# A change to a kernel

A Trainium2 kernel in raw Bass. Each change is traced through the code before it is run; then its result is given, and at the end why.

## The inputs

From the reference program:

~~~python
kernel_name = 'mk_xattn_ffn_d1_seqx_r8_ee8f6a'
~~~

The reference program's inputs, by name, type and shape:

~~~text
x: float32 [4, 256, 128]
ctx_1024: float32 [4, 256, 128]
L0_xattn_Wq: float32 [128, 128]
L0_xattn_bq: float32 [128]
L0_xattn_Wk: float32 [128, 128]
L0_xattn_bk: float32 [128]
L0_xattn_Wv: float32 [128, 128]
L0_xattn_bv: float32 [128]
L0_xattn_Er: float32 [256, 8]
L0_ffn_gate: float32 [128, 8]
L0_ffn_W1: float32 [8, 128, 256]
L0_ffn_b1: float32 [8, 256]
L0_ffn_W2: float32 [8, 256, 128]
L0_ffn_b2: float32 [8, 128]
~~~

## The kernel

This version passes the check below. Parts that the changes do not touch are left out, as marked.

~~~python
from contextlib import ExitStack
import numpy as np
from concourse import mybir
F32 = mybir.dt.float32
BF16 = mybir.dt.bfloat16
ALU = mybir.AluOpType
ACT = mybir.ActivationFunctionType
AX = mybir.AxisListType
B, S, D, H, DH = 4, 256, 128, 16, 8
E, HID = 8, 256
P = 128
TILES = B * S // P
ROWS = 8
GROUPS = 4
BLOCK = ROWS * GROUPS
BLOCKS = B * S // BLOCK
PER_BATCH = S // BLOCK
PER_TILE = P // BLOCK
CHUNKS = 2 * E
K_ROWS = ROWS * DH + ROWS
ER_W = S + BLOCK
MASKED = -1e30
EPS = 1e-5
SCALE = float(DH) ** -0.5
TIE = 1.2e-38
HT_BUFS = 3
def shape_constants():
    part = np.arange(P)
    row_mask = (part[:, None] % ROWS == np.arange(ROWS)).astype(np.float32)
    head_mask = (part[:, None] // DH == np.arange(H)).astype(np.float32)
    mask_rows = (np.arange(ROWS)[:, None] == np.tile(np.arange(ROWS), H)).astype(np.float32)
    mask_er = np.where(np.arange(ER_W)[None, :] - np.arange(ROWS)[:, None] >= S, MASKED, 0.0).astype(np.float32)
    i, j = np.meshgrid(np.arange(E), np.arange(E), indexing="ij")
    tie = np.broadcast_to(np.where(j < i, TIE, 0.0).astype(np.float32).reshape(1, E * E), (P, E * E))
    wide = np.concatenate([np.eye(P, dtype=np.float32), row_mask, head_mask, tie], axis=1)
    return {"const_wide": np.ascontiguousarray(wide), "const_rows": mask_rows, "const_er": mask_er}
MIXED = [0, 7, 1, 6, 2, 5, 3, 4]
ORDER = [(b, k) for b in range(B) for k in MIXED]
TILE_OF = [2 * b + k // PER_TILE for b, k in ORDER]
FIRST_BLOCK = [TILE_OF.index(u) for u in range(TILES)]
LAST_BLOCK = [max(n for n in range(BLOCKS) if TILE_OF[n] == u) for u in range(TILES)]
JOBS = [[2 * b, 2 * b + 1] for b in range(B)]
def units_of(n):
    keys = BLOCK * (ORDER[n][1] + 1)
    return [(c, c * P, min(P, keys - c * P)) for c in range((keys + P - 1) // P)]
LAG = 1
FFN_AFTER = [8 * b + 11 + 2 * LAG for b in range(B - 2)]
UNITS_BEFORE = [0]
for _n in range(BLOCKS):
    UNITS_BEFORE.append(UNITS_BEFORE[-1] + len(units_of(_n)))
KV, LN_T, Q, Q_T, ROWS_0, ROWS_1, ROWS_2, ROWS_3 = range(8)
VALUES_T, LN2_T, GATE, GATE_T = range(4)
VW = 32
WARM = (12, 1, 3, 3, 7, 0, 2)
PREP_AT = [[(n // PER_BATCH + 1, n % PER_BATCH)] if n // PER_BATCH + 1 < B else [] for n in range(BLOCKS)]
VALUES_AT = {PER_BATCH * (_u // 2) + PER_BATCH - 1 + _u % 2 + LAG: _u for _u in range(TILES - 2)}
TILE_AT = [[] for n in range(BLOCKS)]
for _j in range(B - 1):
    for _i, _job_step in enumerate([(_j, VALUES_T, 2 * _j), (_j, VALUES_T, 2 * _j + 1), (_j, LN2_T, None),
                                    (_j, GATE, None), (_j, GATE_T, None)]):
        TILE_AT[PER_BATCH * (_j + 1) + LAG + _i].append(_job_step)
def tile_count(j, step, u=None):
    before = sum(len(tiles) + 3 for tiles in JOBS[:j])
    return before + (JOBS[j].index(u) + 1 if step == VALUES_T else len(JOBS[j]) + step)
def build(nc, t):
    ctx = ExitStack()
    with ctx:
        def sb(name, shape, dt=F32):
            return ctx.enter_context(nc.sbuf_tensor(name, shape, dt))
        def ps(name, shape, dt=F32):
            return ctx.enter_context(nc.psum_tensor(name, shape, dt))
        def sem(name):
            return ctx.enter_context(nc.semaphore(name))
        x_sb = sb("x_sb", [P, TILES, D])
        ctxT = sb("ctxT", [D, B * S])
        wqT = sb("wqT", [D, D])
        wkT = sb("wkT", [D, D])
        wvT = sb("wvT", [D, D])
        bq_all = sb("bq_all", [P, D])
        bq_scaled = sb("bq_scaled", [P, D])
        bv_all = sb("bv_all", [P, D])
        bk_col = sb("bk_col", [D, 1])
        er_shift = sb("er_shift", [K_ROWS, ER_W])
        wide = sb("wide", [P, P + ROWS + H + E * E])
        ident = wide[:, 0:P]
        row_mask = wide[:, P:P + ROWS]
        head_mask = wide[:, P + ROWS:P + ROWS + H]
        tie_tri = wide[:, P + ROWS + H:].rearrange("p (i j) -> p i j", i=E)
        w1 = sb("w1", [D, E, HID])
        w2 = sb("w2", [P, CHUNKS, D])
# ... lines 91 to 100 left out
        kT = sb("kT", [D, B, S])
# ... lines 102 to 140 left out
        tile_ps = ps("tile_ps", [P, 512])
        prep_ps = ps("prep_ps", [P, 512])
        h_ps = [sc[0][:, 2 * i:2 * i + 2, :] for i in range(2)]
        o_ps = [sc[1][:, 2 * i, :].rearrange("p (s d) -> p s d", d=D) for i in range(2)]
        def prep_bank(b, step):
            if b:
                return prep_ps
            return {KV: tile_ps, LN_T: prep_ps, Q: pt[0], Q_T: pt[1],
                    ROWS_0: sc[1][:, 0:2, :].rearrange("p g n -> p (g n)"),
                    ROWS_1: sc[1][:, 2:4, :].rearrange("p g n -> p (g n)"),
                    ROWS_2: tile_ps, ROWS_3: pt[1]}[step]
        x_loaded = sem("x_loaded")
        rest_loaded = sem("rest_loaded")
        const_loaded = sem("const_loaded")
        er_loaded = sem("er_loaded")
        mask_loaded = sem("mask_loaded")
        wq_loaded = sem("wq_loaded")
        kv_loaded = sem("kv_loaded")
        bias_loaded = sem("bias_loaded")
        ffn_loaded = sem("ffn_loaded")
        stored = sem("stored")
        zeroed = sem("zeroed")
        filled = sem("filled")
        bq_ready = sem("bq_ready")
        var_ready = sem("var_ready")
        rstd_ready = sem("rstd_ready")
        xn_ready = sem("xn_ready")
        prep_done = sem("prep_done")
        prep_copied = sem("prep_copied")
        rows_copied = sem("rows_copied")
        expanded0 = sem("expanded0")
        expanded = sem("expanded")
        odd_copied = sem("odd_copied")
        heads0_ready = sem("heads0_ready")
        heads_ready = sem("heads_ready")
        scores_done = sem("scores_done")
        max_ready = sem("max_ready")
        exp_done = sem("exp_done")
        turned = sem("turned")
# ... lines 180 to 198 left out
        block = ctx.enter_context(nc.Block())
        @block.sync
        def _(sp):
            x_in = t["x"].rearrange("b (s p) d -> p (b s) d", p=P)
            out = t["out"].rearrange("b (s p) d -> p (b s) d", p=P)
            sp.dma_start(x_sb[:, 0:2, :], x_in[:, 0:2, :]).then_inc(x_loaded, 16)
            sp.dma_start(ctxT[:, 0:S], t["ctxT"][:, 0:S]).then_inc(kv_loaded, 16)
            sp.dma_start(wqT[:, :], t["wqT"]).then_inc(wq_loaded, 16)
            sp.dma_start(er_shift[0:ROWS * DH, :], t["er_rows"]).then_inc(er_loaded, 16)
            sp.dma_start(er_shift[ROWS * DH:K_ROWS, :], t["const_er"]).then_inc(er_loaded, 16)
            sp.dma_start(x_sb[:, 2:TILES, :], x_in[:, 2:TILES, :]).then_inc(rest_loaded, 16)
            sp.dma_start(ctxT[:, S:B * S], t["ctxT"][:, S:B * S]).then_inc(rest_loaded, 16)
            sp.dma_start(w1[:, :, :], t["w1"].rearrange("e d h -> d e h")).then_inc(ffn_loaded, 16)
            sp.dma_start(w2[:, :, :], t["w2"].rearrange("e (c p) d -> p (e c) d", p=P)).then_inc(ffn_loaded, 16)
            sp.dma_start(b1_col[:, :], t["b1T"]).then_inc(ffn_loaded, 16)
            sp.dma_start(b2_sb[:, :], t["b2"]).then_inc(ffn_loaded, 16)
            sp.dma_start(gate_sb[:, :], t["gate"]).then_inc(ffn_loaded, 16)
            for b in range(B):
                sp.wait_ge(added, E * (b + 1))
                sp.dma_start(out[:, 2 * b:2 * b + 2, :], x1[:, 2 * b:2 * b + 2, :]).then_inc(stored, 16)
            sp.wait_ge(stored, 16 * B)
        @block.gpsimd
        def _(pool):
            pool.memset(zeros[:, :], 0.0).then_inc(zeroed, 1)
            pool.memset(minus_half[:, :], -0.5).then_inc(filled, 1)
            pool.memset(v_one[:, :, :, DH:DH + 1], 1.0).then_inc(filled, 1)
            pool.memset(v_one[:, :, :, DH + 1:VW], 0.0).then_inc(filled, 1)
            pool.wait_ge(filled, 3)
            pool.wait_ge(var_ready, 1)
            pool.tensor_tensor(rstd[:, 0:2], var_eps[:, 0:2], minus_half[:, 0:2], ALU.pow).then_inc(rstd_ready, 1)
            pool.memset(probsT[:, 0, :, :], 0.0).then_inc(filled, 1)
            pool.memset(probsT[:, 2, :, :], 0.0).then_inc(filled, 1)
            def expand(u):
                s = u % 2
                if s == 0 or u == 1:
                    pool.wait_ge(prep_copied, 4 * (u // 2) + Q + 1)
                if u >= 2:
                    pool.wait_ge(prep_done, 8 * (u // 2 - 1) + (ROWS_1 if s == 0 else ROWS_3) + 1)
                pool.tensor_tensor(
                    q_expand[:, s, :, :].rearrange("p h (r d) -> p h r d", r=ROWS),
                    q_sb[:, s, :].rearrange("p (h d) -> p h d", h=H).unsqueeze(2).to_broadcast([P, H, ROWS, DH]),
                    row_mask.unsqueeze(1).unsqueeze(3).to_broadcast([P, H, ROWS, DH]),
                    ALU.mult).then_inc(expanded, 1)
            def heads(b, s):
                pool.wait_ge(prep_copied, 4 * b + Q_T + 1)
                pool.tensor_tensor(
                    q_heads[:, b % 2, s, :, :, :],
                    qT[:, s, :].rearrange("p (g r) -> p g r", r=ROWS).unsqueeze(2).to_broadcast([P, P // ROWS, H, ROWS]),
                    head_mask.unsqueeze(1).unsqueeze(3).to_broadcast([P, P // ROWS, H, ROWS]),
                    ALU.mult).then_inc(heads_ready, 1)
            def power(j):
                pool.wait_ge(var2_ready, j + 1)
                w = len(JOBS[j])
                pool.tensor_tensor(rstd2[:, 0:w], var_eps2[:, 0:w], minus_half[:, 0:w], ALU.pow
                                   ).then_inc(rstd2_ready, 1)
            pool.wait_ge(const_loaded, 16)
            expand(1)
            heads(0, 1)
            pool.wait_ge(var_ready, 2)
            pool.tensor_tensor(rstd[:, 2:TILES], var_eps[:, 2:TILES], minus_half[:, 2:TILES], ALU.pow
                               ).then_inc(rstd_ready, 1)
            for b in range(1, B):
                expand(2 * b)
                if b >= 2:
                    power(b - 2)
                heads(b, 0)
                expand(2 * b + 1)
                heads(b, 1)
            power(B - 2)
            power(B - 1)
        @block.tensor
        def _(pe):
            def prep(b, step):
                out_ps = prep_bank(b, step)
                if step == KV:
                    pe.wait_ge(kv_loaded, 48)
                    if b > 1:
                        pe.wait_ge(rows_copied, 4 * b)
                    if b > 0:
                        pe.wait_ge(rest_loaded, 32)
                    pe.matmul(out_ps[:, 0:S], wkT[:, :], ctxT[:, b * S:(b + 1) * S], start=True, stop=True)
                    for s in range(2):
                        out = out_ps[:, S + s * P:S + (s + 1) * P]
                        mm = pe.matmul(out, ctxT[:, b * S + s * P:b * S + (s + 1) * P], wvT[:, :],
                                       start=True, stop=True)
                elif step == LN_T:
                    if b > 0:
                        pe.wait_ge(prep_copied, 4 * b + LN_T)
                    else:
                        pe.wait_ge(const_loaded, 16)
                    pe.wait_ge(xn_ready, 2 * b + 2)
                    for s in range(2):
                        mm = pe.transpose(out_ps[:, s * P:(s + 1) * P], xn[:, 2 * b + s, :], ident)
                elif step == Q:
                    pe.wait_ge(prep_copied, 4 * b + Q)
                    pe.wait_ge(wq_loaded, 16)
                    for s in range(2):
                        out = out_ps[:, s * P:(s + 1) * P]
                        mm = pe.matmul(out, xnT[:, s * P:(s + 1) * P], wqT[:, :], start=True, stop=True)
                elif step == Q_T:
                    pe.wait_ge(prep_copied, 4 * b + Q_T)
                    for s in range(2):
                        mm = pe.transpose(out_ps[:, s * P:(s + 1) * P], q_sb[:, s, :], ident)
                else:
                    i = step - ROWS_0
                    s = i // 2
                    if b > 0 and i > 0:
                        pe.wait_ge(rows_copied, 4 * b + i)
                    else:
                        pe.wait_ge(prep_copied, 4 * b + (KV + 1 if i else 4))
                    if b == 0 and s == 0:
                        pe.wait_ge(expanded0, 1)
                    else:
                        pe.wait_ge(expanded, 2 * b + s)
                    for j in range(4):
                        h = 8 * (i % 2) + 2 * j
                        pair = q_expand[:, s, h:h + 2, :].rearrange("p h c -> p (h c)")
                        mm = pe.transpose(out_ps[:, j * P:(j + 1) * P], pair, ident)
                mm.then_inc(prep_done, 1)
            def scores(n):
                b, k = ORDER[n]
                s = k // PER_TILE
                if n == FIRST_BLOCK[2 * b + s]:
                    pe.wait_ge(rows_copied, 4 * b + 2 * s + 2)
                    pe.wait_ge(prep_copied, 4 * b + KV + 1)
                    if n == 0:
                        pe.wait_ge(odd_copied, 2)
                        pe.wait_ge(heads0_ready, 1)
                    else:
                        pe.wait_ge(heads_ready, 2 * b + s)
                if n == 1:
                    pe.wait_ge(heads0_ready, 2)
                if n == 0:
                    pe.wait_ge(er_loaded, 32)
                    pe.wait_ge(mask_loaded, 16)
                if n >= 2:
                    pe.wait_ge(exp_done, n - 1)
                if n - 1 in FFN_AFTER:
                    pe.wait_ge(relu_done, E * (FFN_AFTER.index(n - 1) + 1))
                if n - 2 in FFN_AFTER:
                    pe.wait_ge(added, E * (FFN_AFTER.index(n - 2) + 1))
                keys = BLOCK * (k + 1)
                for g in range(GROUPS):
                    row0 = BLOCK * k + ROWS * g
                    seen = row0 + ROWS
                    group = (row0 - P * s) // ROWS
                    pe.matmul(sc[n % 2][:, g, 0:keys],
                              q_rows[:, b % 2, s, group, :, :].rearrange("p h r -> p (h r)"),
                              er_shift[:, S - 1 - row0:S - 1 - row0 + keys],
                              start=True, stop=False, skip_group_check=True)
                    mm = pe.matmul(sc[n % 2][:, g, 0:seen],
                                   q_heads[:, b % 2, s, group, :, :].rearrange("p h r -> p (h r)"),
                                   kT[:, b, 0:seen], start=False, stop=True, skip_group_check=True)
                mm.then_inc(scores_done, 1)
            def turn(n):
                pe.wait_ge(exp_done, n + 1)
                for c, key0, keys in units_of(n):
                    unit = UNITS_BEFORE[n] + c
                    if unit >= 2:
                        pe.wait_ge(turned_copied, unit - 1)
                    elif unit == 1:
                        pe.wait_ge(rows_copied, 4)
                    for g in range(GROUPS):
                        mm = pe.transpose(pt[unit % 2][0:keys, g * P:(g + 1) * P],
                                          probs[:, n % 3, g, key0:key0 + keys], ident)
                    mm.then_inc(turned, 1)
            def values(u):
                b, s = divmod(u, 2)
                pe.wait_ge(turned_copied, UNITS_BEFORE[LAST_BLOCK[u] + 1])
                if u == 0:
                    pe.wait_ge(filled, 5)
                elif s == 0:
                    pe.wait_ge(tile_copied, 3 * b)
                else:
                    pe.wait_ge(pv_copied, u)
                pe.wait_ge(prep_copied, 4 * b + KV + 1)
                for m in range(H // 4):
                    for c in range(s + 1):
                        for q in range(4):
                            mm = pe.matmul(tile_ps[VW * q:VW * (q + 1), P * m:P * (m + 1)],
                                           v_one[:, 2 * b + c, 4 * m + q, :], probsT[:, s + c, 4 * m + q, :],
                                           start=(c == 0), stop=(c == s), tile_position=(0, VW * q))
                mm.then_inc(pv_done, 1)
            def tile(j, step, u):
                last = JOBS[j][-1]
                if step == VALUES_T:
                    pe.wait_ge(pv_copied, last + 1)
                    if u > JOBS[j][0]:
                        pe.wait_ge(pv_used, u)
                    for m in range(H // 4):
                        mm = pe.transpose(tile_ps[:, P * m:P * (m + 1)], pv_sb[:, u % 2, m, :], ident)
                elif step == LN2_T:
                    pe.wait_ge(pv_used, last + 1)
                    pe.wait_ge(xn2_ready, j + 1)
                    for i in range(len(JOBS[j])):
                        mm = pe.transpose(tile_ps[:, P * i:P * (i + 1)], xn2[:, i, :], ident)
                elif step == GATE:
                    pe.wait_ge(tile_copied, 3 * j + 1)
                    pe.wait_ge(ffn_loaded, 80)
                    for i, u in enumerate(JOBS[j]):
                        mm = pe.matmul(tile_ps[:, E * i:E * (i + 1)], xn2T[:, u, :], gate_sb[:, :],
                                       start=True, stop=True)
                else:
                    pe.wait_ge(tile_copied, 3 * j + 2)
                    pe.wait_ge(gates_ready, j + 1)
                    for i, u in enumerate(JOBS[j]):
                        mm = pe.transpose(tile_ps[0:E, P * i:P * (i + 1)], gates[:, u, :], ident)
                mm.then_inc(tile_done, 1)
            def bias2(b):
                pe.wait_ge(tile_copied, 3 * (b + 1))
                pe.wait_ge(added, E * b)
                for s in range(2):
                    mm = pe.matmul(o_ps[1][:, s, :], gatesT[:, 2 * b + s, :], b2_sb[:, :],
                                   start=True, stop=True)
                mm.then_inc(bias2_done, 1)
            def hidden(b, e):
                i = E * b + e
                if e == 0:
                    pe.wait_ge(tile_copied, 3 * b + 1)
                    if b == B - 2:
                        pe.wait_ge(exp_done, BLOCKS - 1)
                if i >= 2:
                    pe.wait_ge(relu_done, i - 1)
                tok = xn2T[:, 2 * b:2 * b + 2, :].rearrange("p t n -> p (t n)")
                for c in range(2):
                    mm = pe.matmul(h_ps[i % 2][:, c, :], w1[:, e, P * c:P * (c + 1)], tok, start=True, stop=True)
                mm.then_inc(h_done, 1)
            def expert(b, e):
                i = E * b + e
                pe.wait_ge(relu_done, i + 1)
                if e == 0:
                    pe.wait_ge(exp_done, min(FFN_AFTER[b] + 1 if b < len(FFN_AFTER) else BLOCKS, BLOCKS))
                if e == 1:
                    pe.wait_ge(bias2_added, b + 1)
# ... lines 433 to 439 left out
            def ffn(b, n):
                hidden(b, 0)
                hidden(b, 1)
                turn(n)
                expert(b, 0)
                bias2(b)
                for e in range(1, E):
                    if e + 1 < E:
                        hidden(b, e + 1)
                    expert(b, e)
            def keep_clock(count):
                for _ in range(count):
                    pe.matmul(sc[0][:, 0:2, :].rearrange("p g n -> p (g n)"), zeros[:, 0:P], zeros[:, P:],
                              start=True, stop=True)
            pe.wait_ge(zeroed, 1)
            keep_clock(WARM[0])
            for step in range(ROWS_2):
                prep(0, step)
                keep_clock(WARM[1 + step])
            for n in range(BLOCKS):
                scores(n)
                if n == 0:
                    prep(0, ROWS_2)
                    prep(0, ROWS_3)
                for b, step in PREP_AT[n]:
                    if step < ROWS_0:
                        prep(b, step)
                if n in VALUES_AT:
# ... lines 468 to 473 left out
                for b, step in PREP_AT[n]:
                    if step >= ROWS_0:
                        prep(b, step)
                for j, step, u in TILE_AT[n]:
# ... lines 478 to 501 left out
            expert(b, 5)
            tile(j, GATE, None)
            hidden(b, 7)
            expert(b, 6)
            hidden(b + 1, 0)
            expert(b, 7)
            hidden(b + 1, 1)
            tile(j, GATE_T, None)
            expert(b + 1, 0)
            bias2(b + 1)
            for e in range(1, E):
                if e + 1 < E:
                    hidden(b + 1, e + 1)
                expert(b + 1, e)
        @block.scalar
        def _(act):
            act.dma_start(wide[:, :], t["const_wide"]).then_inc(const_loaded, 16)
            act.dma_start(wkT[:, :], t["wkT"]).then_inc(kv_loaded, 16)
            act.dma_start(wvT[:, :], t["wvT"]).then_inc(kv_loaded, 16)
            act.dma_start(bq_all[:, :], t["bq"].partition_broadcast(P)).then_inc(bias_loaded, 16)
            act.dma_start(bv_all[:, :], t["bv"].partition_broadcast(P)).then_inc(bias_loaded, 16)
            act.dma_start(bk_col[:, :], t["bk"]).then_inc(bias_loaded, 16)
            act.dma_start(q_rows[ROWS * DH:K_ROWS, :, :, :, :, :].rearrange("p a s g h r -> p (a s g) (h r)"),
                          t["const_rows"].unsqueeze(1).to_broadcast([ROWS, 4 * P // ROWS, P])
                          ).then_inc(mask_loaded, 16)
            def rows_out(b, i):
                act.wait_ge(prep_done, 8 * b + ROWS_0 + i + 1)
                s, h0 = i // 2, 8 * (i % 2)
                src = prep_bank(b, ROWS_0 + i)[:, :].rearrange("p (j g r) -> p j g r", j=4, r=ROWS)
                dst = q_rows[:, b % 2, s, :, h0:h0 + 8, :].rearrange("p g (j o) r -> p o j g r", o=2)
                last = act.activation(dst[0:64, 0, :, :, :], src[0:64, :, :, :], ACT.Copy)
                if b or s:
                    last = act.activation(dst[0:64, 1, :, :, :], src[64:128, :, :, :], ACT.Copy)
                last.then_inc(rows_copied, 1)
            def exponents(n):
                act.wait_ge(max_ready, n + 1)
                if n >= 3:
                    act.wait_ge(turned, UNITS_BEFORE[n - 2])
                keys = BLOCK * (ORDER[n][1] + 1)
                for g in range(GROUPS):
                    last = act.activation(probs[:, n % 3, g, 0:keys], sc[n % 2][:, g, 0:keys], ACT.Exp,
                                          bias=neg_max[:, n % 4, g:g + 1])
                last.then_inc(exp_done, 1)
            def values_out(u):
                act.wait_ge(pv_done, u + 1)
                act.activation(pv_sb[:, u % 2, :, :].rearrange("p m n -> p (m n)"), tile_ps[:, :], ACT.Copy
                               ).then_inc(pv_copied, 1)
            def gate_exponents(j):
                act.wait_ge(top_ready, j + 1)
                for i in range(len(JOBS[j])):
                    last = act.activation(gate_exp[:, i, :], logits[:, i, :], ACT.Exp, bias=neg_top[:, i:i + 1],
                                          accum_out=gate_sum[:, i:i + 1])
                last.then_inc(gate_exp_ready, 1)
            def relu(b, e):
                i = E * b + e
                act.wait_ge(h_done, i + 1)
                if i >= HT_BUFS:
                    act.wait_ge(expert_done, i - HT_BUFS + 1)
                if i == 0:
                    act.wait_ge(ffn_loaded, 80)
                for c in range(2):
                    last = act.activation(hT[:, i % HT_BUFS, c, :], h_ps[i % 2][:, c, :], ACT.Relu,
                                          bias=b1_col[:, 2 * e + c:2 * e + c + 1])
                last.then_inc(relu_done, 1)
            rows_out(0, 0)
            rows_out(0, 1)
            for n in range(BLOCKS):
                exponents(n)
                if n in VALUES_AT:
                    values_out(VALUES_AT[n])
                if n == 0:
                    rows_out(0, 2)
                    rows_out(0, 3)
                for b, step in PREP_AT[n]:
                    if step >= ROWS_0:
                        rows_out(b, step - ROWS_0)
                for j, step, u in TILE_AT[n]:
                    if step == GATE:
# ... lines 580 to 596 left out
        def _(dve):
            chain = [0]
            def link(ins):
                chain[0] += 1
                ins.then_inc(dve_chain, 1)
                dve.wait_ge(dve_chain, chain[0])
            def prep_out(b, step):
                dve.wait_ge(prep_done, 8 * b + step + 1)
                src = prep_bank(b, step)
                if step == LN_T:
                    dve.tensor_copy(xnT[:, :], src[:, 0:S]).then_inc(prep_copied, 1)
                elif step == KV:
                    dve.tensor_scalar(kT[:, b, :], src[:, 0:S], bk_col[:, 0:1], None, ALU.add)
                    bv = bv_all[:, :].rearrange("p (h d) -> p h d", h=H).unsqueeze(1).to_broadcast([P, 2, H, DH])
                    dve.tensor_tensor(v_one[:, 2 * b:2 * b + 2, :, 0:DH],
                                      src[:, S:2 * S].rearrange("p (s h d) -> p s h d", s=2, h=H),
                                      bv, ALU.add).then_inc(prep_copied, 1)
                elif step == Q:
                    dve.scalar_tensor_tensor(out=q_sb[:, :, :], in0=src[:, 0:S].rearrange("p (s d) -> p s d", s=2),
                                             scalar=SCALE, in1=bq_scaled[:, :].unsqueeze(1).to_broadcast([P, 2, D]),
                                             op0=ALU.mult, op1=ALU.add).then_inc(prep_copied, 1)
                elif step == Q_T:
                    if b:
                        dve.wait_ge(heads_ready, 2 * b - 1)
                    dve.tensor_copy(qT[:, :, :].rearrange("p s n -> p (s n)"), src[:, 0:S]
                                    ).then_inc(prep_copied, 1)
            def expand0():
                dve.wait_ge(prep_copied, Q + 1)
                dve.tensor_tensor(
                    q_expand[:, 0, :, :].rearrange("p h (r d) -> p h r d", r=ROWS),
                    q_sb[:, 0, :].rearrange("p (h d) -> p h d", h=H).unsqueeze(2).to_broadcast([P, H, ROWS, DH]),
                    row_mask.unsqueeze(1).unsqueeze(3).to_broadcast([P, H, ROWS, DH]),
                    ALU.mult).then_inc(expanded0, 1)
            def odd_rows(i):
                dve.wait_ge(prep_done, ROWS_0 + i + 1)
                src = prep_bank(0, ROWS_0 + i)[:, :].rearrange("p (j g r) -> p j g r", j=4, r=ROWS)
                dst = q_rows[:, 0, 0, :, 8 * i:8 * i + 8, :].rearrange("p g (j o) r -> p o j g r", o=2)
                dve.tensor_copy(dst[0:64, 1, :, :, :], src[64:128, :, :, :]).then_inc(odd_copied, 1)
            def heads0(g0, g1):
                dve.wait_ge(prep_copied, 4)
                dve.tensor_tensor(
                    q_heads[:, 0, 0, g0:g1, :, :],
                    qT[:, 0, ROWS * g0:ROWS * g1].rearrange("p (g r) -> p g r", r=ROWS).unsqueeze(2)
                    .to_broadcast([P, g1 - g0, H, ROWS]),
                    head_mask.unsqueeze(1).unsqueeze(3).to_broadcast([P, g1 - g0, H, ROWS]),
                    ALU.mult).then_inc(heads0_ready, 1)
            def maxima(n):
                dve.wait_ge(scores_done, n + 1)
                keys = BLOCK * (ORDER[n][1] + 1)
                dve.tensor_reduce(neg_max[:, n % 4, :], sc[n % 2][:, :, 0:keys], AX.X, ALU.max,
                                  negate=True).then_inc(max_ready, 1)
# ... lines 648 to 662 left out
            def residual(j, u):
# ... lines 664 to 666 left out
                dve.tensor_tensor(attn[:, :, :], pv[:, :, 0:DH],
                                  inv_sum[:, :].unsqueeze(2).to_broadcast([P, H, DH]), ALU.mult).then_inc(pv_used, 1)
                dve.wait_ge(pv_used, u + 1)
                link(dve.tensor_tensor(x1[:, u, :], attn[:, :, :].rearrange("p h d -> p (h d)"), x_sb[:, u, :],
# ... lines 671 to 676 left out
            def norm2(j):
                dve.wait_ge(rstd2_ready, j + 1)
                if j:
                    dve.wait_ge(tile_done, tile_count(j - 1, LN2_T))
                for i, u in enumerate(JOBS[j]):
                    last = dve.tensor_scalar(xn2[:, i, :], x1[:, u, :], mean_var2[:, i, 0:1], rstd2[:, i:i + 1],
                                             ALU.subtract, ALU.mult)
                last.then_inc(xn2_ready, 1)
# ... lines 685 to 704 left out
            def add_bias2(b):
                dve.wait_ge(bias2_done, b + 1)
                dve.wait_ge(added, E * b + 1)
                dve.tensor_tensor(x1[:, 2 * b:2 * b + 2, :], o_ps[1], x1[:, 2 * b:2 * b + 2, :], ALU.add
                                  ).then_inc(bias2_added, 1)
# ... lines 710 to 746 left out
            def variances(u0, u1):
                for u in range(u0, u1):
                    ins = dve.bn_stats(stats[:, u, :], x_sb[:, u, :])
                link(ins)
                for u in range(u0, u1):
                    ins = dve.bn_aggr(mean_var[:, u, :], stats[:, u, :])
                link(ins)
                dve.tensor_scalar(var_eps[:, u0:u1], mean_var[:, u0:u1, 1], EPS, None, ALU.add
                                  ).then_inc(var_ready, 1)
            def norm1(u0, u1):
                for u in range(u0, u1):
                    dve.tensor_scalar(xn[:, u, :], x_sb[:, u, :], mean_var[:, u, 0:1], rstd[:, u:u + 1],
                                      ALU.subtract, ALU.mult).then_inc(xn_ready, 1)
            dve.wait_ge(x_loaded, 16)
            variances(0, 2)
            dve.wait_ge(rstd_ready, 1)
            norm1(0, 2)
            dve.wait_ge(bias_loaded, 48)
            prep_out(0, KV)
            dve.tensor_scalar(bq_scaled[:, :], bq_all[:, :], SCALE, None, ALU.mult).then_inc(bq_ready, 1)
            prep_out(0, LN_T)
            dve.wait_ge(bq_ready, 1)
            prep_out(0, Q)
            dve.wait_ge(const_loaded, 16)
            expand0()
            prep_out(0, Q_T)
            heads0(0, GROUPS)
            odd_rows(0)
            odd_rows(1)
            heads0(GROUPS, P // ROWS)
            for n in range(BLOCKS):
                maxima(n)
                if n == 0:
                    dve.wait_ge(rest_loaded, 32)
                    variances(2, TILES)
                if n % PER_BATCH == PER_BATCH - 2 and n // PER_BATCH + 2 < B:
                    norm1(2 * (n // PER_BATCH + 2), 2 * (n // PER_BATCH + 3))
                for b, step in PREP_AT[n]:
                    if step < ROWS_0:
                        prep_out(b, step)
                if n == 0:
                    dve.wait_ge(rstd_ready, 2)
# ... lines 789 to 824 left out
            add_expert(b, 7)
            tile_out(j, GATE_T, None)
            add_expert(b + 1, 0)
            add_bias2(b + 1)
            for e in range(1, E):
                add_expert(b + 1, e)
def kernel(x, ctx_1024, L0_xattn_Wq, L0_xattn_bq, L0_xattn_Wk, L0_xattn_bk, L0_xattn_Wv, L0_xattn_bv,
           L0_xattn_Er, L0_ffn_gate, L0_ffn_W1, L0_ffn_b1, L0_ffn_W2, L0_ffn_b2):
    import concourse.bacc as bacc
    from concourse.bass_utils import run_bass_kernel_spmd
    a = lambda v: np.ascontiguousarray(np.asarray(v))
    arrays = {
        "x": a(x),
        "ctxT": a(np.asarray(ctx_1024).reshape(B * S, D).T),
        "wqT": a(np.asarray(L0_xattn_Wq).T),
        "wkT": a(np.asarray(L0_xattn_Wk).T),
        "wvT": a(np.asarray(L0_xattn_Wv).T),
        "bq": a(L0_xattn_bq).reshape(1, D),
        "bk": a(L0_xattn_bk).reshape(D, 1),
        "bv": a(L0_xattn_bv).reshape(1, D),
        "er_rows": np.concatenate([np.pad(np.asarray(L0_xattn_Er).T, ((0, 0), (r, BLOCK - r)))
                                   for r in range(ROWS)]),
        "gate": a(L0_ffn_gate),
        "w1": a(L0_ffn_W1),
        "b1T": a(np.asarray(L0_ffn_b1).reshape(CHUNKS, P).T),
        "w2": a(L0_ffn_W2),
        "b2": a(L0_ffn_b2),
    }
    arrays.update(shape_constants())
    nc = bacc.Bacc("TRN2", target_bir_lowering=False, num_devices=1)
    t = {k: nc.dram_tensor("in_" + k, v.shape, mybir.dt.from_np(v.dtype), kind="ExternalInput").ap()
         for k, v in arrays.items()}
    t["out"] = nc.dram_tensor("out", (B, S, D), F32, kind="ExternalOutput").ap()
    build(nc, t)
    r = run_bass_kernel_spmd(nc, [{"in_" + k: v for k, v in arrays.items()}], core_ids=[0])
    return r.results[0]["out"]
~~~

## The check

Each version is built for the chip and then run in the instruction-level simulator with its race detector on. The run must end, and the outputs must be finite and agree with the reference within bounds. A version can fail by a data race, a semaphore race, a deadlock, NaN or inf, wrong values, a read of memory that it has not written, or a refusal by the build. The simulator fills memory that was never written with NaN and refuses most reads of bytes that still belong to an earlier tile.

## Change 1, to the kernel above

~~~diff
--- before.py
+++ after.py
@@ -29,11 +29,12 @@
     row_mask = (part[:, None] % ROWS == np.arange(ROWS)).astype(np.float32)
     head_mask = (part[:, None] // DH == np.arange(H)).astype(np.float32)
     mask_rows = (np.arange(ROWS)[:, None] == np.tile(np.arange(ROWS), H)).astype(np.float32)
-    mask_er = np.where(np.arange(ER_W)[None, :] - np.arange(ROWS)[:, None] >= S, MASKED, 0.0).astype(np.float32)
     i, j = np.meshgrid(np.arange(E), np.arange(E), indexing="ij")
     tie = np.broadcast_to(np.where(j < i, TIE, 0.0).astype(np.float32).reshape(1, E * E), (P, E * E))
     wide = np.concatenate([np.eye(P, dtype=np.float32), row_mask, head_mask, tie], axis=1)
-    return {"const_wide": np.ascontiguousarray(wide), "const_rows": mask_rows, "const_er": mask_er}
+    return {"const_wide": np.ascontiguousarray(wide), "const_rows": mask_rows}
+def mask_columns():
+    return np.where(np.arange(ER_W)[None, :] - np.arange(ROWS)[:, None] >= S, MASKED, 0.0).astype(np.float32)
 MIXED = [0, 7, 1, 6, 2, 5, 3, 4]
 ORDER = [(b, k) for b in range(B) for k in MIXED]
 TILE_OF = [2 * b + k // PER_TILE for b, k in ORDER]
@@ -51,7 +52,7 @@
 KV, LN_T, Q, Q_T, ROWS_0, ROWS_1, ROWS_2, ROWS_3 = range(8)
 VALUES_T, LN2_T, GATE, GATE_T = range(4)
 VW = 32
-WARM = (12, 1, 3, 3, 7, 0, 2)
+WARM = (9, 2, 2, 0, 0, 0, 3)
 PREP_AT = [[(n // PER_BATCH + 1, n % PER_BATCH)] if n // PER_BATCH + 1 < B else [] for n in range(BLOCKS)]
 VALUES_AT = {PER_BATCH * (_u // 2) + PER_BATCH - 1 + _u % 2 + LAG: _u for _u in range(TILES - 2)}
 TILE_AT = [[] for n in range(BLOCKS)]
@@ -59,6 +60,10 @@
     for _i, _job_step in enumerate([(_j, VALUES_T, 2 * _j), (_j, VALUES_T, 2 * _j + 1), (_j, LN2_T, None),
                                     (_j, GATE, None), (_j, GATE_T, None)]):
         TILE_AT[PER_BATCH * (_j + 1) + LAG + _i].append(_job_step)
+def done_count(b, step):
+    return 8 * b + 1 + (step if b or step >= ROWS_0 else (LN_T, Q, Q_T, KV).index(step))
+def copied_count(b, step):
+    return done_count(b, step) - 4 * b
 def tile_count(j, step, u=None):
     before = sum(len(tiles) + 3 for tiles in JOBS[:j])
     return before + (JOBS[j].index(u) + 1 if step == VALUES_T else len(JOBS[j]) + step)
@@ -73,13 +78,12 @@
             return ctx.enter_context(nc.semaphore(name))
         x_sb = sb("x_sb", [P, TILES, D])
         ctxT = sb("ctxT", [D, B * S])
-        wqT = sb("wqT", [D, D])
-        wkT = sb("wkT", [D, D])
-        wvT = sb("wvT", [D, D])
-        bq_all = sb("bq_all", [P, D])
+        wqkv = sb("wqkv", [D, 3 * D + 1])
+        wqT, wkT, wvT = (wqkv[:, i * D:(i + 1) * D] for i in range(3))
+        bk_col = wqkv[:, 3 * D:3 * D + 1]
+        bias_all = sb("bias_all", [P, 2, D])
+        bq_all, bv_all = bias_all[:, 0, :], bias_all[:, 1, :]
         bq_scaled = sb("bq_scaled", [P, D])
-        bv_all = sb("bv_all", [P, D])
-        bk_col = sb("bk_col", [D, 1])
         er_shift = sb("er_shift", [K_ROWS, ER_W])
         wide = sb("wide", [P, P + ROWS + H + E * E])
         ident = wide[:, 0:P]
@@ -154,8 +158,8 @@
         const_loaded = sem("const_loaded")
         er_loaded = sem("er_loaded")
         mask_loaded = sem("mask_loaded")
-        wq_loaded = sem("wq_loaded")
-        kv_loaded = sem("kv_loaded")
+        wqkv_loaded = sem("wqkv_loaded")
+        ctx_loaded = sem("ctx_loaded")
         bias_loaded = sem("bias_loaded")
         ffn_loaded = sem("ffn_loaded")
         stored = sem("stored")
@@ -170,6 +174,7 @@
         rows_copied = sem("rows_copied")
         expanded0 = sem("expanded0")
         expanded = sem("expanded")
+        k0_copied = sem("k0_copied")
         odd_copied = sem("odd_copied")
         heads0_ready = sem("heads0_ready")
         heads_ready = sem("heads_ready")
@@ -202,10 +207,8 @@
             x_in = t["x"].rearrange("b (s p) d -> p (b s) d", p=P)
             out = t["out"].rearrange("b (s p) d -> p (b s) d", p=P)
             sp.dma_start(x_sb[:, 0:2, :], x_in[:, 0:2, :]).then_inc(x_loaded, 16)
-            sp.dma_start(ctxT[:, 0:S], t["ctxT"][:, 0:S]).then_inc(kv_loaded, 16)
-            sp.dma_start(wqT[:, :], t["wqT"]).then_inc(wq_loaded, 16)
-            sp.dma_start(er_shift[0:ROWS * DH, :], t["er_rows"]).then_inc(er_loaded, 16)
-            sp.dma_start(er_shift[ROWS * DH:K_ROWS, :], t["const_er"]).then_inc(er_loaded, 16)
+            sp.dma_start(wqkv[:, :], t["wqkv"]).then_inc(wqkv_loaded, 16)
+            sp.dma_start(er_shift[:, :], t["er_shift"]).then_inc(er_loaded, 16)
             sp.dma_start(x_sb[:, 2:TILES, :], x_in[:, 2:TILES, :]).then_inc(rest_loaded, 16)
             sp.dma_start(ctxT[:, S:B * S], t["ctxT"][:, S:B * S]).then_inc(rest_loaded, 16)
             sp.dma_start(w1[:, :, :], t["w1"].rearrange("e d h -> d e h")).then_inc(ffn_loaded, 16)
@@ -231,7 +234,7 @@
             def expand(u):
                 s = u % 2
                 if s == 0 or u == 1:
-                    pool.wait_ge(prep_copied, 4 * (u // 2) + Q + 1)
+                    pool.wait_ge(prep_copied, copied_count(u // 2, Q))
                 if u >= 2:
                     pool.wait_ge(prep_done, 8 * (u // 2 - 1) + (ROWS_1 if s == 0 else ROWS_3) + 1)
                 pool.tensor_tensor(
@@ -240,7 +243,7 @@
                     row_mask.unsqueeze(1).unsqueeze(3).to_broadcast([P, H, ROWS, DH]),
                     ALU.mult).then_inc(expanded, 1)
             def heads(b, s):
-                pool.wait_ge(prep_copied, 4 * b + Q_T + 1)
+                pool.wait_ge(prep_copied, copied_count(b, Q_T))
                 pool.tensor_tensor(
                     q_heads[:, b % 2, s, :, :, :],
                     qT[:, s, :].rearrange("p (g r) -> p g r", r=ROWS).unsqueeze(2).to_broadcast([P, P // ROWS, H, ROWS]),
@@ -271,7 +274,8 @@
             def prep(b, step):
                 out_ps = prep_bank(b, step)
                 if step == KV:
-                    pe.wait_ge(kv_loaded, 48)
+                    pe.wait_ge(ctx_loaded, 16)
+                    pe.wait_ge(wqkv_loaded, 16)
                     if b > 1:
                         pe.wait_ge(rows_copied, 4 * b)
                     if b > 0:
@@ -283,20 +287,20 @@
                                        start=True, stop=True)
                 elif step == LN_T:
                     if b > 0:
-                        pe.wait_ge(prep_copied, 4 * b + LN_T)
+                        pe.wait_ge(prep_copied, copied_count(b, KV))
                     else:
                         pe.wait_ge(const_loaded, 16)
                     pe.wait_ge(xn_ready, 2 * b + 2)
                     for s in range(2):
                         mm = pe.transpose(out_ps[:, s * P:(s + 1) * P], xn[:, 2 * b + s, :], ident)
                 elif step == Q:
-                    pe.wait_ge(prep_copied, 4 * b + Q)
-                    pe.wait_ge(wq_loaded, 16)
+                    pe.wait_ge(prep_copied, copied_count(b, LN_T))
+                    pe.wait_ge(wqkv_loaded, 16)
                     for s in range(2):
                         out = out_ps[:, s * P:(s + 1) * P]
                         mm = pe.matmul(out, xnT[:, s * P:(s + 1) * P], wqT[:, :], start=True, stop=True)
                 elif step == Q_T:
-                    pe.wait_ge(prep_copied, 4 * b + Q_T)
+                    pe.wait_ge(prep_copied, copied_count(b, Q))
                     for s in range(2):
                         mm = pe.transpose(out_ps[:, s * P:(s + 1) * P], q_sb[:, s, :], ident)
                 else:
@@ -305,7 +309,7 @@
                     if b > 0 and i > 0:
                         pe.wait_ge(rows_copied, 4 * b + i)
                     else:
-                        pe.wait_ge(prep_copied, 4 * b + (KV + 1 if i else 4))
+                        pe.wait_ge(prep_copied, copied_count(b, KV if i > 1 else Q_T))
                     if b == 0 and s == 0:
                         pe.wait_ge(expanded0, 1)
                     else:
@@ -320,7 +324,10 @@
                 s = k // PER_TILE
                 if n == FIRST_BLOCK[2 * b + s]:
                     pe.wait_ge(rows_copied, 4 * b + 2 * s + 2)
-                    pe.wait_ge(prep_copied, 4 * b + KV + 1)
+                    if b:
+                        pe.wait_ge(prep_copied, copied_count(b, KV))
+                    else:
+                        pe.wait_ge(k0_copied, 1)
                     if n == 0:
                         pe.wait_ge(odd_copied, 2)
                         pe.wait_ge(heads0_ready, 1)
@@ -329,7 +336,7 @@
                 if n == 1:
                     pe.wait_ge(heads0_ready, 2)
                 if n == 0:
-                    pe.wait_ge(er_loaded, 32)
+                    pe.wait_ge(er_loaded, 16)
                     pe.wait_ge(mask_loaded, 16)
                 if n >= 2:
                     pe.wait_ge(exp_done, n - 1)
@@ -371,7 +378,7 @@
                     pe.wait_ge(tile_copied, 3 * b)
                 else:
                     pe.wait_ge(pv_copied, u)
-                pe.wait_ge(prep_copied, 4 * b + KV + 1)
+                pe.wait_ge(prep_copied, copied_count(b, KV))
                 for m in range(H // 4):
                     for c in range(s + 1):
                         for q in range(4):
@@ -453,9 +460,9 @@
                               start=True, stop=True)
             pe.wait_ge(zeroed, 1)
             keep_clock(WARM[0])
-            for step in range(ROWS_2):
+            for i, step in enumerate((LN_T, Q, Q_T, KV, ROWS_0, ROWS_1)):
                 prep(0, step)
-                keep_clock(WARM[1 + step])
+                keep_clock(WARM[1 + i])
             for n in range(BLOCKS):
                 scores(n)
                 if n == 0:
@@ -516,16 +523,14 @@
         @block.scalar
         def _(act):
             act.dma_start(wide[:, :], t["const_wide"]).then_inc(const_loaded, 16)
-            act.dma_start(wkT[:, :], t["wkT"]).then_inc(kv_loaded, 16)
-            act.dma_start(wvT[:, :], t["wvT"]).then_inc(kv_loaded, 16)
-            act.dma_start(bq_all[:, :], t["bq"].partition_broadcast(P)).then_inc(bias_loaded, 16)
-            act.dma_start(bv_all[:, :], t["bv"].partition_broadcast(P)).then_inc(bias_loaded, 16)
-            act.dma_start(bk_col[:, :], t["bk"]).then_inc(bias_loaded, 16)
+            act.dma_start(bias_all[:, :, :].rearrange("p i d -> p (i d)"), t["bias"].partition_broadcast(P)
+                          ).then_inc(bias_loaded, 16)
+            act.dma_start(ctxT[:, 0:S], t["ctxT"][:, 0:S]).then_inc(ctx_loaded, 16)
             act.dma_start(q_rows[ROWS * DH:K_ROWS, :, :, :, :, :].rearrange("p a s g h r -> p (a s g) (h r)"),
                           t["const_rows"].unsqueeze(1).to_broadcast([ROWS, 4 * P // ROWS, P])
                           ).then_inc(mask_loaded, 16)
             def rows_out(b, i):
-                act.wait_ge(prep_done, 8 * b + ROWS_0 + i + 1)
+                act.wait_ge(prep_done, done_count(b, ROWS_0 + i))
                 s, h0 = i // 2, 8 * (i % 2)
                 src = prep_bank(b, ROWS_0 + i)[:, :].rearrange("p (j g r) -> p j g r", j=4, r=ROWS)
                 dst = q_rows[:, b % 2, s, :, h0:h0 + 8, :].rearrange("p g (j o) r -> p o j g r", o=2)
@@ -563,6 +568,9 @@
                     last = act.activation(hT[:, i % HT_BUFS, c, :], h_ps[i % 2][:, c, :], ACT.Relu,
                                           bias=b1_col[:, 2 * e + c:2 * e + c + 1])
                 last.then_inc(relu_done, 1)
+            act.wait_ge(prep_done, done_count(0, KV))
+            act.activation(kT[:, 0, :], prep_bank(0, KV)[:, 0:S], ACT.Identity, bias=bk_col
+                           ).then_inc(k0_copied, 1)
             rows_out(0, 0)
             rows_out(0, 1)
             for n in range(BLOCKS):
@@ -601,13 +609,14 @@
                 ins.then_inc(dve_chain, 1)
                 dve.wait_ge(dve_chain, chain[0])
             def prep_out(b, step):
-                dve.wait_ge(prep_done, 8 * b + step + 1)
+                dve.wait_ge(prep_done, done_count(b, step))
                 src = prep_bank(b, step)
                 if step == LN_T:
                     dve.tensor_copy(xnT[:, :], src[:, 0:S]).then_inc(prep_copied, 1)
                 elif step == KV:
-                    dve.tensor_scalar(kT[:, b, :], src[:, 0:S], bk_col[:, 0:1], None, ALU.add)
-                    bv = bv_all[:, :].rearrange("p (h d) -> p h d", h=H).unsqueeze(1).to_broadcast([P, 2, H, DH])
+                    if b:
+                        dve.tensor_scalar(kT[:, b, :], src[:, 0:S], bk_col, None, ALU.add)
+                    bv = bv_all.rearrange("p (h d) -> p h d", h=H).unsqueeze(1).to_broadcast([P, 2, H, DH])
                     dve.tensor_tensor(v_one[:, 2 * b:2 * b + 2, :, 0:DH],
                                       src[:, S:2 * S].rearrange("p (s h d) -> p s h d", s=2, h=H),
                                       bv, ALU.add).then_inc(prep_copied, 1)
@@ -621,19 +630,19 @@
                     dve.tensor_copy(qT[:, :, :].rearrange("p s n -> p (s n)"), src[:, 0:S]
                                     ).then_inc(prep_copied, 1)
             def expand0():
-                dve.wait_ge(prep_copied, Q + 1)
+                dve.wait_ge(prep_copied, copied_count(0, Q))
                 dve.tensor_tensor(
                     q_expand[:, 0, :, :].rearrange("p h (r d) -> p h r d", r=ROWS),
                     q_sb[:, 0, :].rearrange("p (h d) -> p h d", h=H).unsqueeze(2).to_broadcast([P, H, ROWS, DH]),
                     row_mask.unsqueeze(1).unsqueeze(3).to_broadcast([P, H, ROWS, DH]),
                     ALU.mult).then_inc(expanded0, 1)
             def odd_rows(i):
-                dve.wait_ge(prep_done, ROWS_0 + i + 1)
+                dve.wait_ge(prep_done, done_count(0, ROWS_0 + i))
                 src = prep_bank(0, ROWS_0 + i)[:, :].rearrange("p (j g r) -> p j g r", j=4, r=ROWS)
                 dst = q_rows[:, 0, 0, :, 8 * i:8 * i + 8, :].rearrange("p g (j o) r -> p o j g r", o=2)
                 dve.tensor_copy(dst[0:64, 1, :, :, :], src[64:128, :, :, :]).then_inc(odd_copied, 1)
             def heads0(g0, g1):
-                dve.wait_ge(prep_copied, 4)
+                dve.wait_ge(prep_copied, copied_count(0, Q_T))
                 dve.tensor_tensor(
                     q_heads[:, 0, 0, g0:g1, :, :],
                     qT[:, 0, ROWS * g0:ROWS * g1].rearrange("p (g r) -> p g r", r=ROWS).unsqueeze(2)
@@ -761,9 +770,8 @@
             variances(0, 2)
             dve.wait_ge(rstd_ready, 1)
             norm1(0, 2)
-            dve.wait_ge(bias_loaded, 48)
-            prep_out(0, KV)
-            dve.tensor_scalar(bq_scaled[:, :], bq_all[:, :], SCALE, None, ALU.mult).then_inc(bq_ready, 1)
+            dve.wait_ge(bias_loaded, 16)
+            dve.tensor_scalar(bq_scaled[:, :], bq_all, SCALE, None, ALU.mult).then_inc(bq_ready, 1)
             prep_out(0, LN_T)
             dve.wait_ge(bq_ready, 1)
             prep_out(0, Q)
@@ -773,6 +781,7 @@
             heads0(0, GROUPS)
             odd_rows(0)
             odd_rows(1)
+            prep_out(0, KV)
             heads0(GROUPS, P // ROWS)
             for n in range(BLOCKS):
                 maxima(n)
@@ -836,14 +845,11 @@
     arrays = {
         "x": a(x),
         "ctxT": a(np.asarray(ctx_1024).reshape(B * S, D).T),
-        "wqT": a(np.asarray(L0_xattn_Wq).T),
-        "wkT": a(np.asarray(L0_xattn_Wk).T),
-        "wvT": a(np.asarray(L0_xattn_Wv).T),
-        "bq": a(L0_xattn_bq).reshape(1, D),
-        "bk": a(L0_xattn_bk).reshape(D, 1),
-        "bv": a(L0_xattn_bv).reshape(1, D),
-        "er_rows": np.concatenate([np.pad(np.asarray(L0_xattn_Er).T, ((0, 0), (r, BLOCK - r)))
-                                   for r in range(ROWS)]),
+        "wqkv": np.concatenate([np.asarray(L0_xattn_Wq).T, np.asarray(L0_xattn_Wk).T, np.asarray(L0_xattn_Wv).T,
+                                np.asarray(L0_xattn_bk).reshape(D, 1)], axis=1),
+        "bias": np.concatenate([np.asarray(L0_xattn_bq), np.asarray(L0_xattn_bv)]).reshape(1, 2 * D),
+        "er_shift": np.concatenate([np.pad(np.asarray(L0_xattn_Er).T, ((0, 0), (r, BLOCK - r)))
+                                    for r in range(ROWS)] + [mask_columns()]),
         "gate": a(L0_ffn_gate),
         "w1": a(L0_ffn_W1),
         "b1T": a(np.asarray(L0_ffn_b1).reshape(CHUNKS, P).T),
~~~

### Trace

**Step 1. Hunks in order.**
- `shape_constants` loses `const_er`; `mask_columns()` returns the same [8, 288] array.
- `WARM` becomes (9, 2, 2, 0, 0, 0, 3).
- `done_count` and `copied_count` are added, for `prep_done` and `prep_copied`.
- `wqkv` [128, 385] replaces three weight tiles and `bk_col`; `bias_all` [128, 2, 128] replaces two bias tiles.
- `wqkv_loaded`, `ctx_loaded` and `k0_copied` are added; `wq_loaded` and `kv_loaded` go.
- SP queue: one weight DMA and one `er_shift` DMA; the first part of ctxT leaves.
- Pool: `expand` and `heads` thresholds change.
- PE: `prep`, `scores` and `values` waits change; the batch 0 order is LN_T, Q, Q_T, KV, ROWS_0, ROWS_1.
- ACT queue: bias and ctxT DMAs. ACT writes `kT[:, 0, :]` from `tile_ps`.
- DVE: waits use the counters; `prep_out(0, KV)` moves behind `odd_rows(1)` and omits kT for batch 0.
- Host arrays are packed.

**Step 2. Do the counters match the increments?** PE increments `prep_done` for batch 0 as LN_T 1, Q 2, Q_T 3, KV 4, ROWS_0 5, ROWS_1 6, then ROWS_2 7 and ROWS_3 8 after `scores(0)`. `done_count(0, ·)` gives exactly those. DVE increments `prep_copied` as LN_T 1, Q 2, Q_T 3, KV 4, and `copied_count(0, ·)` agrees. For b=1, `done_count` is 9 for KV through 16 for ROWS_3, and `copied_count` is 5, 6, 7, 8. For b=3, KV is 25 and 13, the old `8*b+step+1` and `4*b+KV+1`. All agree.

**Step 3. Packed loads.** `wqkv` columns 0:128, 128:256, 256:384 and 384:385 match Wq.T, Wk.T, Wv.T and bk. The Q and KV steps each wait `wqkv_loaded` 16, one DMA. ACT and DVE read `bk_col` only after a KV `prep_done`, behind PE's wait. KV also waits `ctx_loaded` 16, while b>0 adds `rest_loaded` 32, two DMAs. The bias is [1, 256] broadcast into [128, 256]; `bias_loaded` 16 precedes `bq_scaled` and every use of `bv_all`. No wait expects an increment that was removed.

**Step 4. er_shift.** Eight padded [8, 288] blocks give 64 rows, plus 8 mask rows: 72 = K_ROWS. `er_loaded` 16 fits one DMA. `const_rows` still fills the q_rows mask partitions and keeps `mask_loaded` 16.

**Step 5. Host layout.** `wqkv` is not passed through `a`, and concatenating transposes may yield Fortran order. Could that scramble bytes? The old `er_rows` was also an unwrapped concatenation of padded transposes, so such an array already gave right values through the same call. Shape and dtype remain [128, 385] and fp32. The exact runner conversion is not printed, so a little doubt remains.

**Step 6. First LN_T and Q.** LN_T waits `const_loaded` and `xn_ready` 2 and writes `prep_ps`. DVE copies xnT at `prep_done` 1 and makes `prep_copied` 1. Q waits 1 and writes pt[0]; DVE waited `bq_ready` 1 and writes q_sb, count 2. Q_T waits 2, writes pt[1]; DVE writes qT, count 3. Pool `expand(1)` waits 2 and `heads(0,1)` waits 3, so both read finished data. `expand0` waits its own engine's count 2, and `heads0` waits 3, covering the same-engine read-after-write.

**Step 7. Rows and bank reuse.** ROWS_0 and ROWS_1 wait 3 and `expanded0` 1, writing the two banks of sc[1]. Neither needs KV evacuated. ROWS_2 rewrites `tile_ps`, which now has two readers: ACT for K and DVE for V. Its `prep_copied` wait is 4, the V read. Is the ACT read covered? `prep(0, ROWS_2)` follows `scores(0)` in PE program order, and `scores(0)` executes `pe.wait_ge(k0_copied, 1)`. Both are covered. ROWS_3 reuses pt[1], whose reader finished at count 3.

**Step 8. The new K copy.** `act.activation(kT[:, 0, :], ..., ACT.Identity, bias=bk_col)` computes input plus a [128, 1] fp32 bias, PSUM source and SBUF destination, which ScalarE permits. The ACT wait of 4 follows PE's KV. Readers are batch 0 scores: n=0 and n=1 are the first blocks of tiles 0 and 1, and both wait `k0_copied` 1; later blocks follow in PE order. Batches 1 to 3 keep DVE's kT write and `copied_count(b, KV)`. V readers in `values` wait 4 for batch 0; the rest of that chain is unchanged where printed.

**Step 9. Do ACT and DVE collide in tile_ps?** ACT reads columns 0:256, DVE reads 256:512, both over all quadrants of one bank. The Trainium skill (PSUM) says even two reads by different engines collide when simultaneous, and no semaphore orders these two. DVE reaches its read only after `odd_rows(1)`, which requires `prep_done` 6. ACT can start at 4. Between them lie eight PE transposes and at least the last odd-row copy of 512 elements per partition; the K copy has 256, about 0.5 µs by ScalarE's stated rate and overhead. Normal timing separates them, though an activation table load could eat some margin. The bytes are disjoint and both are reads, so this is no byte race. A detector that demands ordering of reads by bank would object; this suspicion stays partly open.

**Step 10. Can the start-up deadlock?** PE reaches `prep_done` 4 using loads and DVE counts 1 and 2. DVE supplies `expanded0`, then count 3 and `heads0_ready` 1. PE issues ROWS_0 and ROWS_1, giving 5 and 6. ACT performs K, then `rows_out(0,0)` and `(0,1)`, giving `rows_copied` 2. DVE gives `odd_copied` 2. `scores(0)` has everything. DVE then makes count 4 and `heads0_ready` 2 without needing `scores(0)`, so ROWS_2 proceeds. ACT's later row copies give 4, and Pool's `heads_ready` 1 lets `scores(1)` run. The chain ends.

**Step 11. Later overwrites.** `prep(1, KV)` rewrites `prep_ps`, last read by LN_T's copy at count 1, which PE observed before Q. `scores(1)` rewrites sc[1] after `odd_copied` 2 and `rows_copied` 4. `turn(0)` rewrites pt[0] after `exp_done` 1, which follows `max_ready` 1 on DVE, behind the Q copy. Pool `expand(2)` overwrites slot 0 after `prep_done` 6, exactly ROWS_1. `WARM` has six entries past index 0 for six steps, writing only sc[0], which has no reader before scores.

**Step 12. Weighing.** No unmet wait, missing writer or byte overlap was found. The riskiest new access is ACT's read of `tile_ps`: its reuse is closed by `pe.wait_ge(k0_copied, 1)` in `scores(0)`, while the same-bank ACT and DVE reads rest on timing. Left-out lines do not decide these. The forecast is a pass, with a bank conflict as the leading alternative.

Verdict before the run: it passes the check (chance of passing: 83 in 100).

### Result

The version failed with a data race.

~~~text
PsumBankConflict: PSUM bank conflict (core 0): DVE READ(tile_ps) and the earlier Activation READ(tile_ps) both use PSUM bank 6, partitions 0-31, and nothing orders them: the earlier instruction is Activation instruction #5 and engine DVE is only synchronized with Activation instructions through #0.
Prior Instruction I-1525 : ACT Activation wait:S[prep_done]>=4 out=[dt.float32@kT_set:[[1024, 128], [1, 256]]] in=[dt.float32@tile_ps_set:[[512, 128], [1, 256]], dt.float32@wqkv_set+384:[[385, 128], [1, 1]], 1, 0] func=ActivationFunctionType.Identity  update:S[k0_copied]++1
Current Instruction I-1947 : DVE TensorTensor wait:S[prep_done]>=4 out=[dt.float32@v_one_set:[[4096, 128], [32, 32], [1, 8]]] in=[dt.float32@tile_ps_set+256:[[512, 128], [1, 256]], dt.float32@bias_all_set+128:[[256, 128], [0, 2], [1, 128]]] op=AluOpType.add  update:S[prep_copied]++1
~~~

## Why change 1 failed

Another version passed the same check. Against the failing version:

~~~diff
--- before.py
+++ after.py
@@ -781,6 +781,7 @@
             heads0(0, GROUPS)
             odd_rows(0)
             odd_rows(1)
+            dve.wait_ge(k0_copied, 1)
             prep_out(0, KV)
             heads0(GROUPS, P // ROWS)
             for n in range(BLOCKS):
~~~

Change 1 splits the evacuation of `tile_ps` for batch 0 over two engines. ACT runs `act.activation(kT[:, 0, :], prep_bank(0, KV)[:, 0:S], ACT.Identity, bias=bk_col)` and DVE reads `src[:, S:2 * S]` in `prep_out(0, KV)`. Both wait only for `prep_done` 4. The waits DVE passes first, `prep_done` 5 and 6 in `odd_rows`, come from PE, which issues ROWS_0 and ROWS_1 without waiting for `k0_copied`. So nothing puts the ACT read before the DVE read, and the message says so: DVE is synchronized with Activation only through #0, the read is #5. The columns are disjoint, but all 512 fp32 columns form one 2 KiB bank, here bank 6.

The deciding rule is on the Trainium skill's PSUM page and in the message: two engines on one bank and quadrant collide, reads against reads included.

The added `dve.wait_ge(k0_copied, 1)` waits on the increment attached to the ACT read itself, so it cures the fault. On a chip a real overlap raises `PSUM_COLLISION` and spoils data. Here the row transposes and odd-row copies usually lie between the two reads, but ACT may be late, so harm is possible, not certain; not run.

The trace in hindsight. Step 9 found the exact pair, cited the rule and stated that "no semaphore orders these two", then let "Normal timing separates them" outweigh it. The check orders accesses by semaphores, and the result reports the unordered PSUM bank conflict as a data race; the estimate of 0.5 µs had no bearing on that. The step also said "this is no byte race", true but beside the point. Step 12 repeated the error by ranking the conflict as an alternative to a pass.

The printed code sufficed: before `prep_out(0, KV)` DVE never waits for `k0_copied`, `rows_copied` or another semaphore that follows the ACT read. The old kernel was protected because DVE alone read both halves of the KV bank, in its own order. Step 8 checked the readers of kT but not the other reader of the bank. Step 7's order through PE holds for ROWS_2, since `scores(0)` waits `k0_copied`, but it comes too late for the DVE read.

To carry over. When the evacuation of one PSUM bank is split between ScalarE and VectorE and both read the same quadrant, look for a semaphore path from one read to the other, even for disjoint columns; an interval that timing usually provides is not an order.
